# A change to a kernel

A Trainium2 kernel in Tile. Each change is traced through the code before it is run; then its result is given, and at the end why.

## The inputs

From the reference program:

~~~python
kernel_name = 'mk_flamingo_gated_d4_seqx_r8_0dbdb7'
~~~

The reference program's inputs, by name, type and shape:

~~~text
x: float32 [2, 256, 256]
ctx_2048: float32 [2, 512, 256]
mask_BxS2_bk0: bool [2, 512]
g_xattn: float32 [4]
g_ffn: float32 [4]
L0_ffn_W_up: float32 [1024, 256]
L0_ffn_W_gate: float32 [1024, 256]
L0_ffn_W_down: float32 [256, 1024]
L1_xattn_Wq: float32 [256, 2048]
L1_xattn_Wk: float32 [256, 2048]
L1_xattn_Wv: float32 [256, 2048]
L1_xattn_Wo: float32 [2048, 256]
L1_ffn_w_gate_up: float32 [2048, 256]
L1_ffn_w_down: float32 [256, 1024]
L2_xattn_Wq: float32 [256, 256]
L2_xattn_Wg: float32 [256, 256]
L2_xattn_bg: float32 [256]
L2_xattn_Wkv: float32 [512, 256]
L2_xattn_Wo: float32 [256, 256]
L2_ffn_router_w: float32 [256, 8]
L2_ffn_gate_w: float32 [8, 256, 512]
L2_ffn_up_w: float32 [8, 256, 512]
L2_ffn_down_w: float32 [8, 512, 256]
L3_ffn_router: float32 [256, 8]
L3_ffn_w_up_gate: float32 [8, 256, 352]
L3_ffn_w_down: float32 [8, 176, 256]
L3_ffn_shared_w_up_gate: float32 [256, 1408]
L3_ffn_shared_w_down: float32 [704, 256]
~~~

## The kernel

This version passes the check below. Parts that the changes do not touch are left out, as marked.

~~~python
from collections import deque
from contextlib import ExitStack
from functools import partial
import concourse.bass as bass
import concourse.tile as tile
from concourse import mybir
from concourse.masks import make_identity
from concourse._compat import with_exitstack
F32 = mybir.dt.float32
F32R = mybir.dt.float32r
I32 = mybir.dt.int32
U8 = mybir.dt.uint8
AF = mybir.ActivationFunctionType
ALU = mybir.AluOpType
AX = mybir.AxisListType
P = 128
NT = 4
D = 256
T = NT * P
B = 2
M = 512
E = 8
# ... lines 23 to 28 left out
CAP = 160
J = 704
JCH = [(i * P, min(P, J - i * P)) for i in range(6)]
FCH = [(i * P, P) for i in range(8)]
# ... lines 33 to 35 left out
def flamingo(ctx: ExitStack, tc: tile.TileContext, a: dict, out: bass.AP):
    nc = tc.nc
    def pool(name, bufs, space=None):
# ... lines 39 to 41 left out
    q4 = pool("q4", Q4)
# ... lines 43 to 45 left out
    ps_acc = pool("ps_acc", 2, bass.MemoryType.PSUM)
    x = const.tile([P, NT, D], F32, name="x")
    ctx_nat = const.tile([P, B, 2, 2 * D], F32, name="ctx_nat")
    ctxT = const.tile([P, B, 2, M], F32, name="ctxT")
# ... lines 50 to 86 left out
    router3 = const.tile([P, 2, E], F32, name="router3")
    nc.sync.dma_start(router3, a["router3"].rearrange("(k p) e -> p k e", p=P))
# ... lines 89 to 96 left out
    before = const.tile([P, P], F32R, name="before")
# ... lines 98 to 112 left out
    for e in range(E):
        nc.gpsimd.memset(rev[:, :, e : e + 1], float(E - e))
    base3 = const.tile([P, NT, E], F32, name="base3")
    for e in range(E):
        last_const = nc.gpsimd.memset(base3[:, :, e : e + 1], float(CAP * e))
    dram = pool("slots", 1, bass.MemoryType.DRAM)
    xg = dram.tile([E * CAP, D], F32, name="xg")
    og = dram.tile([E * CAP, D], F32, name="og")
# ... lines 121 to 144 left out
    line, pool_line, pe_line = [], [], []
    def inline(i, line=line):
        if line:
            if line[-1] is not None:
                behind(i, line[-1], "in the order of the text")
            line[:] = [i]
        return i
    def norm_stats(n):
        st = small.tile([P, 6], F32, tag="st", name="st", bufs=4)
        mv = small.tile([P, 2], F32, tag="mv", name="mv", bufs=4)
        rstd = small.tile([P, 1], F32, tag="rstd", name="rstd", bufs=4)
        inline(nc.vector.bn_stats(st, x[:, n, :]))
        inline(nc.vector.bn_aggr(mv, st))
        inline(nc.gpsimd.tensor_tensor(rstd, mv[:, 1:2], eps_ln, ALU.add), pool_line)
        inline(nc.gpsimd.tensor_tensor(rstd, rstd, less_half, ALU.pow), pool_line)
        return mv[:, 0:1], rstd
    def norm_apply(n, xn, stats):
        inline(nc.vector.tensor_scalar(xn[:, n, :], x[:, n, :], *stats, ALU.subtract, ALU.mult))
    def norm_tiles(take, xn=None):
        ready = 0 if xn is None else NT
        if xn is None:
            xn = q4.tile([P, NT, D], F32, tag="q4", name="xn")
        for n in range(NT):
            if not ready:
                norm_apply(n, xn, norm_stats(n))
            tr = ps_tr.tile([P, 2, P], F32, tag="tr", name="tr")
            for k in range(2):
                inline(nc.tensor.transpose(tr[:, k, :], xn[:, n, k * P : (k + 1) * P], ident), pe_line)
            take(n, tr)
        return xn
    def tokens(t, n):
        return t[:, n // 2, :, n % 2 * P : (n % 2 + 1) * P]
    def batch(t, k, ts=slice(0, T)):
        return t[:, ts.start // 256 : ts.stop // 256, k, :]
    def normed_T(keep=False):
        xT = q4.tile([P, B, 2, 256], F32, tag="q4", name="xT")
        xn = norm_tiles(lambda n, tr: nc.scalar.copy(tokens(xT, n), tr))
        return (xn, xT) if keep else xT
    def by_batch(chunks, split=2):
        for b in range(B):
            for ci in range(split):
                yield ci, chunks[ci], slice(b * 256, (b + 1) * 256)
        for ci in range(split, len(chunks)):
            yield ci, chunks[ci], slice(0, T)
    def mm(shape=None):
        return ps_mm.tile(shape or [P, 512], F32, tag="mm", name="mm")
    def chain(dst, pairs):
        for i, (lhsT, rhs) in enumerate(pairs):
            inline(nc.tensor.matmul(dst, lhsT=lhsT, rhs=rhs, start=(i == 0), stop=(i == len(pairs) - 1)), pe_line)
    def add_to_x(n, acc, scalar, cols=slice(0, D)):
        return inline(nc.vector.scalar_tensor_tensor(x[:, n, cols], acc, scalar, x[:, n, cols], ALU.mult, ALU.add))
    def softmax_rows(scores, total):
        nmax = small.tile([P, 1], F32, tag="nmax", name="nmax")
        nc.vector.reduce_max(nmax, scores, axis=AX.X, negate=True)
        pr = q2.tile([P, M], F32, tag="q2", name="prob")
        nc.scalar.activation(pr, scores, AF.Exp, bias=nmax, accum_out=total)
        return pr
    silus = []
# ... lines 203 to 209 stand in the diff
                ps[ci] = mm(), mm()
            pa, pb = ps[ci]
            for w, p in ((act_w, pa), (lin_w, pb)):
                chain(p[:sz, ts], [(w(k, off, sz), batch(xT, k, ts)) for k in range(2)])
            if ts.stop == T:
# ... lines 215 to 220 stand in the diff
            chain(acc, [(hT[ci // 2][:sz, ci % 2, n * P : (n + 1) * P], w(ci, sz)) for ci, (_, sz) in enumerate(chunks)])
            add_to_x(n, acc, scalar(n))
    signs, scales, bounds, parts = [], [], [], []
    def ternary_sum(w):
        part = small.tile([P, 1], F32, tag="tq", name="tq_part")
        inline(nc.vector.tensor_reduce(part, w, AX.X, ALU.add, apply_absolute_value=True))
        parts.append(part)
    def ternary_scale(tot):
        i = nc.tensor.matmul(tot, lhsT=ones, rhs=parts[len(scales)], start=True, stop=True)
        sc = small.tile([P, 3], F32, tag="tq_sc", name="tq_sc", bufs=3)
        inline(nc.vector.tensor_scalar(sc[:, 0:1], tot, 1.0 / (1024 * D), 1e-8, ALU.mult, ALU.add))
        inline(nc.vector.tensor_scalar_mul(sc[:, 1:2], sc[:, 0:1], 0.5))
        inline(nc.vector.tensor_scalar_mul(sc[:, 2:3], sc[:, 0:1], -0.5))
        scales.append(sc[:, 0:1])
        bounds.append(sc)
        return i
    below = deque()
    def ternary_below(w):
        for i in range(2):
            wi, sc = l0_w[w][:, i * 1024 : (i + 1) * 1024], bounds[w]
            t = q4.tile([P, 1024], F32, tag="q4", name="tern")
            inline(nc.gpsimd.tensor_scalar(t, wi, sc[:, 2:3], None, ALU.is_lt), pool_line)
            below.append((wi, sc, t))
    def ternary_signs():
        for _ in range(2):
            wi, sc, t = below.popleft()
            signs.append(q4.tile([P, 1024], F32R, tag="q4", name="signs"))
            inline(nc.vector.scalar_tensor_tensor(signs[-1], wi, sc[:, 1:2], t, ALU.is_gt, ALU.subtract))
    def halves(hi, lo, v):
        top = q2.tile([P, T], F32, tag="q2", name="top")
# ... lines 251 to 257 left out
    xn = q4.tile([P, NT, D], F32, tag="q4", name="xn")
# ... lines 259 to 261 left out
    line.append(None)
# ... lines 263 to 268 left out
    for i in range(2):
        inline(nc.vector.reduce_sum(par[:, i : i + 1], same_head[:, i::2, 0], axis=AX.X))
# ... lines 271 to 280 left out
    def queries(tiles, stats):
        for n, st in zip(tiles, stats):
            norm_apply(n, xn, st)
            for i in range(2):
                inline(nc.vector.tensor_scalar(qm[:, n, i, :], xn[:, n, :], par[:, i : i + 1], 0.25, ALU.mult, ALU.mult))
# ... lines 286 to 289 left out
    for b in range(B):
# ... lines 291 to 301 left out
    def l0_scores(n, i, half):
        b, hf = n // 2, n % 2
        ps = [ps_l0.tile([P, 2, D], F32, tag="s0", name="s0") for _ in range(4)]
# ... lines 305 to 310 left out
        es = [q2.tile([P, 2, D], F32, tag="q2", name="e0") for _ in range(4)]
        for j in range(4):
            exps.append(nc.scalar.activation(es[j], ps[j], AF.Exp))
        return es
    def l0_values(n, i, half, es, acc):
        b, hf = n // 2, n % 2
        for k in range(2):
            c = 2 * half + k
            for j in range(4):
                in_turn(nc.tensor.matmul(acc[32 * j : 32 * j + 32, :], lhsT=vo[:, b, c, 4 * hf + j, i, :],
                                         rhs=es[j][:, k, :], start=(c == 0), stop=(c == 3)))
    def l0_join(i, acc, mixed):
        for m in range(2):
# ... lines 324 to 326 left out
            else:
                inline(nc.vector.scalar_tensor_tensor(mixed[:, m, :], acc, ours, mixed[:, m, :], ALU.mult, ALU.add))
    def l0_exchange(mixed, scale=False, end=False):
        p = ps_acc.tile([P, 2, D], F32, tag="acc", name="den") if end else ps_l0.tile([P, 2, D], F32, tag="s0", name="den")
# ... lines 331 to 341 left out
    xn0 = q4.tile([P, NT, D], F32, tag="q4", name="xn")
    mixed, acc, es, stats = {}, {}, {}, {}
    for s in range(18):
        n = s // 4
        if s < 16:
            es[s] = l0_scores(n, s // 2 % 2, s % 2)
        if 1 <= s <= 16:
            m, i, half = (s - 1) // 4, (s - 1) // 2 % 2, (s - 1) % 2
            if half == 0:
                acc[m, i] = ps_acc.tile([P, D], F32, tag="acc", name="acc")
            l0_values(m, i, half, es.pop(s - 1), acc[m, i])
# ... lines 353 to 361 left out
        if s % 4 == 2 and s < 16:
            mixed[n] = q2.tile([P, 2, D], F32, tag="q2", name="mixed")
            l0_join(0, acc[n, 0], mixed[n])
            if n == 0:
                queries([2, 3], [norm_stats(m) for m in (2, 3)])
            else:
                ternary_signs()
            if n:
                norm_apply(n - 1, xn0, stats[n - 1])
# ... lines 371 to 374 left out
        if s % 4 == 1 and s > 1:
            den = l0_exchange(mixed[n - 1], n == 2, n == 4)
            l0_finish(n - 1, den, mixed[n - 1])
            stats[n - 1] = norm_stats(n - 1)
            if n < 3:
                ternary_below(n)
    norm_apply(3, xn0, stats[3])
    line.clear()
    pool_line.clear()
    l0_psum.close()
    ps_mm = pool("ps_mm", 4, bass.MemoryType.PSUM)
    ps_tr = pool("ps_tr", 2, bass.MemoryType.PSUM)
    HD = 128
    def l1_values_of(g):
        v = slab[:, 8 + 2 * (g % 2) : 10 + 2 * (g % 2), :].rearrange("p s (m c) -> p (s m) c", m=4)
        for mt in range(8):
            p = mm()
# ... lines 392 to 395 left out
    def l1_keys_of(h):
        kT = q4.tile([P, B * M], F32, tag="q4", name="kT")
        for b in range(B):
            p = mm()
            chain(p, [(l1_w[h // 4][1][:, k, (h % 4) * HD : (h % 4 + 1) * HD], ctxT[:, b, k, :])
                      for k in range(2)])
            nc.scalar.copy(kT[:, b * M : (b + 1) * M], p)
        return kT
    v_next = l1_values_of(0)
    def transposed(pr, dst, view=None):
        tr = ps_tr.tile([P, 4, P], F32, tag="tr", name="tr")
        for c in range(4):
            inline(nc.tensor.transpose(tr[:, c, :], pr[:, c * P : (c + 1) * P] if view is None else view(pr, c), ident), pe_line)
        evict(dst, tr)
    def dense_ffn(layer, act, lin, dn):
        xT = normed_T()
        aw = act.rearrange("p (k e) -> p k e", k=2)
# ... lines 413 to 419 stand in the diff
        def split(n, tr):
            top = q1.tile([P, 2, P], F32, tag="q1", name="topx")
            nc.vector.tensor_scalar(top.bitcast(I32), tr.bitcast(I32), -4096, None, ALU.bitwise_and)
            nc.scalar.copy(tokens(xs[0], n), top)
            nc.vector.tensor_sub(tokens(xs[1], n), tr, top)
        norm_tiles(split, xn0)
        s2 = small.tile([P, 1], F32, tag="s2", name="s2", bufs=1)
        nc.vector.tensor_mul(s2, scales[1], scales[2])
        nc.vector.tensor_mul(s2, s2, gf(0))
        outs = [ps_acc.tile([P, T], F32, tag="acc", name="outT") for _ in range(2)]
        def l0_down(c, h):
            w = signs[4 + c // 4].rearrange("p (c d) -> p c d", d=D)[:, c % 4, :]
            for dh in range(2):
                for i in range(2):
                    nc.tensor.matmul(outs[dh], lhsT=w[:, dh * P : (dh + 1) * P], rhs=h[:, i, :],
                                     start=(c == 0 and i == 0), stop=(c == 7 and i == 1))
        ps = {}
        for c, _, ts in by_batch(FCH):
            if c not in ps:
                ps[c] = mm(), mm()
            for w, p in zip((0, 2), ps[c]):
                chain(p[:, ts], [(signs[w + k][:, c * P : (c + 1) * P], batch(h, k, ts)) for k in range(2) for h in xs])
            if ts.stop == T:
                s = q2.tile([P, T], F32, tag="q2", name="silu")
                nc.scalar.activation(s, ps[c][0], AF.Silu, scale=scales[0])
                nc.vector.tensor_mul(s, s, ps[c][1])
                h = q4.tile([P, 2, T], F32R, tag="q4", name="hT")
# ... lines 447 to 449 left out
        for dh in range(2):
            p = outs[dh]
            o = q2.tile([P, T], F32, tag="q2", name="o0")
# ... lines 453 to 457 left out
            nc.vector.scalar_tensor_tensor(cols, tr, s2, cols, ALU.mult, ALU.add)
# ... lines 459 to 461 left out
    xT = normed_T()
    def l1_scores(b, qT, kT):
        cols = slice(b * 256, (b + 1) * 256)
        es = []
        for half in range(2):
            s = mm([P, 2, D])
# ... lines 468 to 472 left out
            es.append(e)
        t = q2.tile([P, 2, D], F32, tag="q2", name="t1")
        nc.vector.tensor_add(t, es[0], es[1])
        nc.vector.tensor_add(t[:, 0, :], t[:, 0, :], t[:, 1, :])
        return es, t
    def l1_attend(b, hl, v, es, t, oT):
        acc = ps_acc.tile([P, 2, D], F32, tag="acc", name="acc")
        chain(acc[:, 0, :], [(v[:, b * 4 + c, hl * HD : (hl + 1) * HD], es[c // 2][:, c % 2, :]) for c in range(4)])
# ... lines 481 to 486 left out
    def l1_out(g, oTs):
        wo = l1_w[g][3]
        for n in range(NT):
            acc = ps_acc.tile([P, D], F32, tag="acc", name="acc")
# ... lines 491 to 497 left out
    for g in range(4):
        v, oTs = v_next, []
        for hl in range(4):
            h = 4 * g + hl
            kT = keys.popleft()
            qT = q2.tile([P, T], F32, tag="q2", name="qT")
            p = mm()
            chain(p, [(l1_w[g][0][:, k, hl * HD : (hl + 1) * HD], batch(xT, k)) for k in range(2)])
            nc.scalar.activation(qT, p, AF.Copy, scale=HD ** -0.5)
            oT = q2.tile([P, T], F32, tag="q2", name="oT")
            oTs.append(oT)
            for b in range(B):
                es, t = l1_scores(b, qT, kT)
                later(lambda b=b, hl=hl, v=v, es=es, t=t, oT=oT: l1_attend(b, hl, v, es, t, oT), 1)
# ... lines 512 to 521 left out
    iota = q4.tile([P, SL], F32, tag="q4", name="iota")
    iota_i = q4.tile([P, SL], I32, tag="q4", name="iota_i")
# ... lines 524 to 532 left out
    near1 = small.tile([P, E], F32, tag="near", name="near", bufs=1)
    far = small.tile([P, E], F32, tag="far", name="far", bufs=1)
    nc.vector.tensor_copy(near1, iota[:, 1:512:64])
    nc.vector.tensor_scalar(far, near1, -1.0, 449.0, ALU.mult, ALU.add)
# ... lines 537 to 545 left out
    nc.gpsimd.dma_start(xg.rearrange("(g p) d -> p g d", p=P), zero.unsqueeze(1).to_broadcast([P, E * CAP // P, D]))
# ... lines 547 to 553 left out
    k2 = [q4.tile([P, 4, D], F32, tag="q4", name="k2") for _ in range(B)]
    v2 = [q4.tile([P, 3, 2, P + 1], F32, tag="q4", name="v2") for _ in range(3)]
    for t in v2:
        nc.gpsimd.memset(t[:, :, :, P : P + 1], 1.0)
    kv = q2.tile([P, B, 2, P], F32, tag="q2", name="kv")
    ks = small.tile([P, B, 2, 8], F32, tag="ks2", name="ks2", bufs=1)
    for t in (line, pe_line):
# ... lines 561 to 566 left out
    def positives(dst, z, t):
        inline(nc.vector.scalar_tensor_tensor(dst, z, 0.0, t, ALU.max, ALU.add))
    def keys2(mt):
        p = mm()
# ... lines 571 to 576 left out
    def products2(w, b):
        p = mm([P, 2, 256])
# ... lines 579 to 581 left out
    gate2 = q4.tile([P, 2, T], F32, tag="q4", name="gate2")
# ... lines 583 to 587 left out
    def summary2(b):
        for dh in range(2):
            p = ps_acc.tile([P, D], F32, tag="acc", name="acc")
# ... lines 591 to 595 left out
            inline(nc.vector.scalar_tensor_tensor(kv[:, b, dh, :], p[:, 0:P], 0.5, same_flat, ALU.mult, ALU.mult))
    def sums2(b):
        den = ps_acc.tile([P, 2, 2, 8], F32, tag="acc", name="den2")
# ... lines 599 to 601 left out
        num = mm([P, 2, 256])
# ... lines 603 to 610 left out
    def gated2(b, num):
        for i in range(2):
            g = gate2[:, :, (2 * b + i) * P : (2 * b + i + 1) * P]
            inline(nc.vector.scalar_tensor_tensor(g, g, 1.0, num[:, :, i * P : (i + 1) * P], ALU.add, ALU.mult))
    def spread2(wide_r):
        rs = ps_tr.tile([P, 2, 2, P], F32, tag="tr", name="tr")
        for i in range(2):
            for dh in range(2):
                inline(nc.tensor.transpose(rs[:, i, dh, :], wide_r[:, i, dh * P : (dh + 1) * P], ident), pe_line)
# ... lines 620 to 624 left out
    def out2(n):
        acc = ps_acc.tile([P, D], F32, tag="acc", name="acc")
        chain(acc, [(gate2[:, dh, n * P : (n + 1) * P], woT2[:, dh, :]) for dh in range(2)])
        add_to_x(n, acc, gx(2))
    xn = q4.tile([P, NT, D], F32, tag="q4", name="xn")
    for n in range(NT - 1):
        norm_apply(n, xn, norm_stats(n))
    last = norm_stats(NT - 1)
    dst0, z0 = keys2(0)
    t0 = negatives(z0)
    norm_apply(NT - 1, xn, last)
    positives(dst0, z0, t0)
    whole_keys2(1)
    xT = q4.tile([P, B, 2, 256], F32, tag="q4", name="xT")
    norm_tiles(lambda n, tr: nc.scalar.copy(tokens(xT, n), tr), xn)
    qry2 = q4.tile([P, B, 2, 256], F32, tag="q4", name="qry2")
    zs = [products2(wq2, b) for b in range(B)]
    ts = [negatives(z) for z in zs]
    for b in range(B):
        positives(qry2[:, b], zs[b], ts[b])
# ... lines 645 to 656 left out
    xn = q4.tile([P, NT, D], F32, tag="q4", name="xn")
    stats2 = [norm_stats(n) for n in range(2)]
    whole_keys2(7)
    for n in range(2):
        norm_apply(n, xn, stats2[n])
    gates2(1)
    summary2(1)
    xT = q4.tile([P, B, 2, 256], F32, tag="q4", name="xT")
    lgt = mm([P, NT, E])
    def logits2(n):
        tr = ps_tr.tile([P, 2, P], F32, tag="tr", name="tr")
        for k in range(2):
            inline(nc.tensor.transpose(tr[:, k, :], xn[:, n, k * P : (k + 1) * P], ident), pe_line)
        nc.scalar.copy(tokens(xT, n), tr)
        return lambda: chain(lgt[:, n, :], [(tokens(xT, n)[:, k, :], router2[:, k, :]) for k in range(2)])
    xh = q4.tile([P, NT, D], F32R, tag="q4", name="xh")
    xl = q4.tile([P, NT, D], F32R, tag="q4", name="xl")
# ... lines 674 to 678 left out
    rest = [logits2(n) for n in range(2)]
    num, wide_r = sums2(1)
    gated2(1, num)
    for n in range(2):
        halves2(n)
    for fn in rest:
        fn()
    scaled2(1, spread2(wide_r))
    stats2 = []
    for n in (2, 3):
        out2(n)
        stats2.append(norm_stats(n))
    for n in (2, 3):
        norm_apply(n, xn, stats2[n - 2])
    rest = [logits2(n) for n in (2, 3)]
# ... lines 694 to 704 stand in the diff
        for i in range(1, NT):
            inline(nc.tensor.matmul(p[:, i:, :], lhsT=ones_r, rhs=hot[:, 0 : NT - i, :], start=False, stop=(i == NT - 1)),
                   pe_line)
        return p
    def rtile(shape=(P, NT, E), dtype=F32):
        return small.tile(list(shape), dtype, tag=f"r{len(shape)}", name="route", bufs=12)
    def wide(t):
        return t.unsqueeze(2).to_broadcast([P, NT, E])
    def first_max(scores):
        m, s = rtile((P, NT)), rtile((P, NT))
        hot = rtile()
        inline(nc.vector.reduce_max(m, scores, axis=AX.X))
        inline(nc.vector.tensor_tensor(hot, scores, wide(m), ALU.is_equal))
        inline(nc.vector.tensor_mul(hot, hot, rev))
        inline(nc.vector.reduce_max(s, hot, axis=AX.X))
        first = rtile(dtype=F32R)
        inline(nc.vector.tensor_tensor(first, hot, wide(s), ALU.is_equal))
        return m, first
    prob = rtile()
    last = nc.scalar.activation(prob, lgt, AF.Exp, scale=-1.0)
# ... lines 725 to 727 left out
    top, hot = first_max(prob)
# ... lines 729 to 732 left out
    place = ranks(hot)
    counts = mm([P, NT, E])
    chain(counts, [(ones_r, hot)])
    hot = hot.bitcast(F32)
# ... lines 737 to 742 left out
    inline(nc.vector.tensor_tensor(u, place, near1.unsqueeze(1).to_broadcast([P, NT, E]), ALU.add))
    inline(nc.vector.scalar_tensor_tensor(t, place, 64.0, hot, ALU.is_lt, ALU.mult))
    inline(nc.vector.tensor_mul(v, t, u))
    early = rtile((P, NT))
    inline(nc.vector.reduce_sum(early, v, axis=AX.X))
    inline(nc.vector.tensor_scalar_add(early, early, -1.0))
    there = [q4.tile([P, SL], F32R, tag="q4", name="there") for _ in range(NT)]
# ... lines 750 to 755 left out
    inline(nc.vector.reduce_sum(count, counts.rearrange("p n e -> p e n"), axis=AX.X))
    inline(nc.vector.tensor_tensor(steps, count.unsqueeze(2).to_broadcast([P, E, 14]),
                                   iota[:, 64:512:BLK].unsqueeze(1).to_broadcast([P, E, 14]), ALU.is_gt))
    inline(nc.vector.reduce_sum(nb, steps, axis=AX.X))
    cum = q1.tile([P, E, E], F32, tag="q1", name="cum")
    inline(nc.vector.tensor_tensor(cum, upto, nb.unsqueeze(1).to_broadcast([P, E, E]), ALU.mult))
    inline(nc.vector.reduce_sum(end, cum, axis=AX.X))
    inline(nc.vector.tensor_sub(nb, end, nb))
    inline(nc.vector.scalar_tensor_tensor(nb, nb, float(BLK), far, ALU.mult, ALU.add))
    inline(nc.vector.tensor_scalar(t, place, 64.0, None, ALU.is_ge))
    inline(nc.vector.tensor_tensor(t, t, nb.unsqueeze(1).to_broadcast([P, NT, E]), ALU.mult))
    inline(nc.vector.tensor_add(t, t, u))
    inline(nc.vector.tensor_mul(t, t, hot))
    slot = rtile((P, NT))
    inline(nc.vector.reduce_sum(slot, t, axis=AX.X))
# ... lines 771 to 777 left out
    inline(nc.vector.reduce_sum(owner, ended, axis=AX.X))
    owner_i = small.tile([P, E], I32, tag="owner_i", name="owner_i", bufs=1)
    inline(nc.vector.tensor_scalar(owner_i, owner, float(E - 1), None, ALU.min))
    _, owners = nc.values_load_multi_w_load_instructions(
        owner_i[0:1, :], engines=[mybir.EngineType.SP], min_val=0, max_val=E - 1,
        skip_runtime_bounds_check_because="a count, cut at 7")
    xsT = [q4.tile([P, SL], F32, tag="q4", name="xsT") for _ in range(2)]
    for k in range(2):
        p = mm()
# ... lines 787 to 789 left out
    inline(nc.vector.tensor_tensor(diag, ident.unsqueeze(1).to_broadcast([P, NT, P]),
                                   slot.unsqueeze(2).to_broadcast([P, NT, P]), ALU.mult))
# ... lines 792 to 794 left out
    line.clear()
    row = q2.tile([P, T], F32, tag="q2", name="row")
    def second_rows():
        p = mm([P, 2, SL - 512])
# ... lines 799 to 802 left out
        p = mm()
# ... lines 804 to 807 left out
    def l2_up(q):
        pa, pb = mm(), mm()
        for w, ps in ((0, pa), (1, pb)):
            for k in range(2):
                for j in range(4):
                    inline(nc.tensor.matmul(ps[j * BLK : (j + 1) * BLK, :],
                                            lhsT=xsT[k][:, (4 * q + j) * BLK : (4 * q + j + 1) * BLK],
                                            rhs=gu2[:, home(q, j), w, k, :], start=(k == 0), stop=(k == 1)), pe_line)
# ... lines 816 to 818 left out
        s = q2.tile([P, T], F32, tag="q2", name="silu")
        nc.scalar.activation(s, pa, AF.Silu)
        h = q2.tile([P, T], F32, tag="q2", name="h2")
        nc.vector.tensor_mul(h, s, pb)
        return h
    def l2_turn(h):
        hT = q2.tile([P, 4, P], F32, tag="q2", name="hT2")
        transposed(h, hT)
        return hT
    def l2_down(q, hT):
        acc = ps_tr.tile([P, D], F32, tag="tr", name="acc2")
        for c in range(4):
            for j in range(4):
                inline(nc.tensor.matmul(acc[j * BLK : (j + 1) * BLK, :], lhsT=hT[:, c, j * BLK : (j + 1) * BLK],
                                        rhs=dn2[:, home(q, j), c, :], start=(c == 0), stop=(c == 3)), pe_line)
# ... lines 834 to 843 left out
    def l2_mask(q):
        back = q2.tile([P, T], F32R, tag="q2", name="back")
        nc.vector.tensor_scalar(back, row, own[:, q : q + 1], None, ALU.is_equal)
        return back
    def l2_back(q, o, back, y):
        for n in range(NT):
            for i in range(2):
                inline(nc.tensor.matmul(y[n // 2][:, n % 2, :], lhsT=back[:, n * P : (n + 1) * P], rhs=o[:, i, :],
                                        start=(q == 0 and n % 2 == 0 and i == 0),
                                        stop=(q == QUADS - 1 and n % 2 == 1 and i == 1)), pe_line)
    y = [ps_acc.tile([P, 2, D], F32, tag="acc", name="y2") for _ in range(2)]
    hTs, os, backs = {}, {}, {}
    for q in range(QUADS + 2):
        if q < QUADS:
            h = l2_up(q)
        if q == 4:
            sh = [load(4 + k, f"l3_sh{k}") for k in range(2)]
# ... lines 861 to 873 left out
    pe_line.clear()
    shd = slab[:, 0, 0 : 6 * D].rearrange("p (c d) -> p c d", d=D)
    nc.sync.dma_start(shd[:, 0:5, :], a["l3_shd"][0 : 5 * P, :].rearrange("(c p) d -> p c d", p=P))
    nc.sync.dma_start(shd[0:64, 5, :], a["l3_shd"][5 * P : J, :])
    fill = small.tile([P, 2 * B, 2], F32, tag="fill3", name="fill3", bufs=1)
    named = small.tile([P, 8], F32, tag="named", name="named", bufs=1)
    nc.gpsimd.tensor_copy(named, mask_u8)
    nc.gpsimd.tensor_scalar(fill.rearrange("p h r -> p (h r)"), named, -1.0, 1e30, ALU.add, ALU.mult)
    none = const.tile([P, B], F32, name="none")
    p = ps_tr.tile([P, B, 4], F32, tag="tr", name="tr")
    nc.tensor.matmul(p.rearrange("p b c -> p (b c)"), lhsT=ones, rhs=named, start=True, stop=True)
    nc.vector.reduce_sum(none, p, axis=AX.X)
    nc.vector.tensor_scalar(none, none, 0.0, None, ALU.is_le)
    for t in (line, pe_line):
        t.append(None)
    xn = q4.tile([P, NT, D], F32, tag="q4", name="xn")
    xT = q4.tile([P, B, 2, 256], F32, tag="q4", name="xT")
    ctxT_rows3 = ctxT.rearrange("p b k (h i r) -> p b k h i r", h=2, r=2)
    stats3, es3 = {}, {}
    def l3_stats(n):
        add_to_x(n, y[n // 2][:, n % 2, :], c2[:, n : n + 1])
        stats3[n] = norm_stats(n)
    def l3_turned(n):
        tr = ps_tr.tile([P, 2, P], F32, tag="tr", name="tr")
        for k in range(2):
            inline(nc.tensor.transpose(tr[:, k, :], xn[:, n, k * P : (k + 1) * P], ident), pe_line)
        nc.scalar.copy(tokens(xT, n), tr)
    def l3_scores(b, ps, ts):
        for hf in range(2):
            for r in range(2):
                chain(ps[hf][:, r, ts], [(ctxT_rows3[:, b, k, hf, :, r], xT[:, b, k, ts]) for k in range(2)])
    def l3_exps(b, ps):
        es = []
        for hf in range(2):
            e = q2.tile([P, 2, D], F32, tag="q2", name="e3")
            for r in range(2):
                nc.scalar.activation(e[:, r, :], ps[hf][:, r, :], AF.Exp, bias=fill[:, 2 * b + hf, r : r + 1], scale=1.0 / 16.0)
            es.append(e)
        t = q2.tile([P, 2, D], F32, tag="q2", name="t3")
        inline(nc.vector.tensor_add(t, es[0], es[1]))
        inline(nc.vector.tensor_add(t[:, 0, :], t[:, 0, :], t[:, 1, :]))
        return es, t
    def l3_sums(b, t):
# ... lines 917 to 919 left out
        d, r = (small.tile([P, 2], F32, tag="d3", name="d3", bufs=4) for _ in range(2))
        inline(nc.vector.tensor_scalar(d, den, none[:, b : b + 1], None, ALU.add))
# ... lines 922 to 927 left out
    def l3_values(n, es, g):
        acc = ps_acc.tile([P, D], F32, tag="acc", name="acc")
        chain(acc, [(es[hf][:, r, n % 2 * P : (n % 2 + 1) * P], ctx_nat[:, n // 2, hf, r * D : (r + 1) * D])
                    for hf in range(2) for r in range(2)])
        add_to_x(n, acc, g[:, n % 2 : n % 2 + 1])
    ps3 = [[mm([P, 2, D]) for _ in range(2)] for _ in range(B)]
    l3_stats(0)
    l3_stats(1)
    norm_apply(0, xn, stats3[0])
    l3_stats(2)
    norm_apply(1, xn, stats3[1])
    l3_stats(3)
    norm_apply(2, xn, stats3[2])
    norm_apply(3, xn, stats3[3])
    for n in range(2):
        l3_turned(n)
        l3_scores(0, ps3[0], slice(n * P, (n + 1) * P))
# ... lines 945 to 988 stand in the diff
            i = nc.gpsimd.indirect_dma_start(
                out=xg, out_offset=bass.IndirectOffsetOnAxis(ap=goes[:, k, n : n + 1], axis=0),
                in_=xn[:, n, :], in_offset=None, bounds_check=E * CAP - 1, oob_is_err=False)
# ... lines 992 to 999 stand in the diff
    nc.vector.tensor_scalar_add(w1, w2_, 1.0)
    nc.vector.reciprocal(w1, w1)
    nc.vector.tensor_mul(w2_, w2_, w1)
    for k, w in enumerate((w1, w2_)):
        nc.vector.tensor_mul(kept[:, k, :], kept[:, k, :], w)
    nc.vector.tensor_scalar_mul(kept, kept, gf(3))
    xgT = slab[:, 1:3, 0 : E * CAP]
    xg_rows = xg.rearrange("(g r p) d -> g p r d", p=P, r=2)
    for g in range(5):
        t = q2.tile([P, 2, D], F32, tag="q2", name="xg_sb")
        back = nc.sync.dma_start(t, xg_rows[g])
        for i in sent:
            tc.add_manual_dep(back.ins, i.ins.name, mybir.DependencyInfo(mybir.DependencyClass.Sync, mybir.DependencyReason.DATA),
                              reason="rows of every scatter are read")
        tr = ps_tr.tile([P, 4, P], F32, tag="tr", name="tr")
# ... lines 1015 to 1018 left out
    def l3_hidden(e):
        gu = gu3[e // 2].rearrange("p (e k i) -> p e k i", e=2, k=2)[:, e % 2]
        cols = slice(e * CAP, (e + 1) * CAP)
        pa, pb = mm([88, 2, CAP]), mm([88, 2, CAP])
# ... lines 1023 to 1025 left out
        s = q2.tile([88, 2, CAP], F32, tag="q2", name="silu3")
        nc.scalar.activation(s, pa, AF.Silu)
        hT = q2.tile([88, 2, CAP], F32, tag="q2", name="hT3")
        nc.vector.tensor_mul(hT, s, pb)
        return hT
    def l3_down(e, hT):
        dw = dn3[e // 4].rearrange("p (e c d) -> p e c d", e=4, d=D)[:, e % 4]
        acc = ps_acc.tile([80, 2, D], F32, tag="acc", name="acc")
        for h in range(2):
            chain(acc[:, h, :], [(hT[:, c, h * 80 : h * 80 + 80], dw[:, c, :]) for c in range(2)])
        o = q2.tile([80, 2, D], F32, tag="q2", name="o3")
        evict(o, acc)
        nc.sync.dma_start(og[e * CAP : (e + 1) * CAP, :].rearrange("(h p) d -> p h d", p=80), o)
    for e in range(E):
        hT = l3_hidden(e)
        later(lambda e=e, hT=hT: l3_down(e, hT), 1)
    flush()
    down(hS, JCH, lambda c, s: shd[:s, c, :], lambda n: gf(3))
    for n in range(NT):
        o = q2.tile([P, 2, D], F32, tag="q2", name="o3g")
        for k in range(2):
            nc.gpsimd.indirect_dma_start(
                out=o[:, k, :], out_offset=None, in_=og,
                in_offset=bass.IndirectOffsetOnAxis(ap=slots[:, k, n : n + 1], axis=0))
        for k in range(2):
            add_to_x(n, o[:, k, :], kept[:, k, n : n + 1])
        nc.sync.dma_start(out[n * P : (n + 1) * P, :], x[:, n, :])
    off = small.tile([P, 2], F32, tag="off", name="off", bufs=1)
    nc.vector.tensor_reduce(off[:, 0:1], all_t, AX.X, ALU.max)
    nc.vector.reciprocal(off[:, 0:1], off[:, 0:1])
    nc.vector.tensor_reduce(off[:, 1:2], all_r, AX.X, ALU.max)
# ... lines 1057 to 1060 left out
    good = ps_acc.tile([P, D], F32, tag="acc", name="good")
    nc.tensor.matmul(good[:, 0:1], lhsT=ones, rhs=off[:, 0:1], start=True, stop=True)
    bad = small.tile([P, 1], I32, tag="bad", name="bad", bufs=1)
    nc.vector.tensor_scalar(bad, good[:, 0:1], float(P), None, ALU.is_lt)
    return nc.values_load(bad[0:1, 0:1], min_val=0, max_val=1, skip_runtime_bounds_check_because="a comparison's result is 0 or 1")
@with_exitstack
def general(ctx: ExitStack, tc: tile.TileContext, a: dict, out: bass.AP):
    nc = tc.nc
    def pool(name, bufs, space=None):
# ... lines 1070 to 1077 left out
    ps_mm = pool("ps_mm", 4, bass.MemoryType.PSUM)
    ps_tr = pool("ps_tr", 2, bass.MemoryType.PSUM)
    ps_acc = pool("ps_acc", 2, bass.MemoryType.PSUM)
    x = const.tile([P, NT, D], F32, name="x")
    nc.sync.dma_start(x, a["x"].rearrange("(n p) d -> p n d", p=P))
    ctx_nat = const.tile([P, B, 2, 2 * D], F32, name="ctx_nat")
# ... lines 1084 to 1087 left out
    ctxT = const.tile([P, 2, B * M], F32, name="ctxT")
# ... lines 1089 to 1092 left out
    mask_words = const.tile([P, B * M // 4], I32, name="mask_words")
# ... lines 1094 to 1099 left out
    router3 = const.tile([P, 2, E], F32, name="router3")
    nc.scalar.dma_start(router3, a["router3"].rearrange("(k p) e -> p k e", p=P))
# ... lines 1102 to 1109 left out
    tiles, finished = {}, set()
    def load_more():
        while len(tiles) < len(order):
# ... lines 1113 to 1122 left out
            if nm == "l3_shd":
                w = wpool.tile([P, 6, D], F32, tag="w", name=nm)
                nc.sync.dma_start(w[:, 0:5, :], a[nm][0 : 5 * P, :].rearrange("(c p) d -> p c d", p=P))
                nc.sync.dma_start(w[0:64, 5, :], a[nm][5 * P : J, :])
# ... lines 1127 to 1139 left out
    before = const.tile([P, P], F32, name="before")
# ... lines 1141 to 1150 left out
    for i in range(2):
        nc.vector.reduce_sum(par[:, i : i + 1], same_head[:, i::2, 0], axis=AX.X)
# ... lines 1153 to 1156 left out
    for e in range(E):
        nc.gpsimd.memset(rev[:, :, e : e + 1], float(E - e))
# ... lines 1159 to 1179 left out
    def layernorm():
# ... lines 1181 to 1183 left out
        xn = xnp.tile([P, NT, D], F32, tag="xn", name="xn", bufs=1)
# ... lines 1185 to 1189 left out
        for n in range(NT):
            nc.vector.tensor_scalar(xn[:, n, :], x[:, n, :], mv[:, n, 0:1], rstd[:, n : n + 1],
                                    ALU.subtract, ALU.mult)
        return xn
    def normed_T():
        xn = layernorm()
        xT = xnp.tile([P, 2, T], F32, tag="xT", name="xT")
        for k in range(2):
            tr = ps_tr.tile([P, NT, P], F32, tag="tr", name="tr")
            for n in range(NT):
                nc.tensor.transpose(tr[:, n, :], xn[:, n, k * P : (k + 1) * P], ident)
            evict(xT[:, k, :], tr.rearrange("p n t -> p (n t)"))
        return xT
    def mm(shape=None):
        return ps_mm.tile(shape or [P, 512], F32, tag="mm", name="mm")
    def chain(dst, pairs):
        for i, (lhsT, rhs) in enumerate(pairs):
            nc.tensor.matmul(dst, lhsT=lhsT, rhs=rhs, start=(i == 0), stop=(i == len(pairs) - 1))
    def add_to_x(n, acc, scalar, cols=slice(0, D)):
        nc.vector.scalar_tensor_tensor(x[:, n, cols], acc, scalar, x[:, n, cols], ALU.mult, ALU.add)
    def softmax_rows(scores, total):
        nmax = small.tile([P, 1], F32, tag="nmax", name="nmax")
        nc.vector.reduce_max(nmax, scores, axis=AX.X, negate=True)
# ... lines 1213 to 1215 left out
    def hidden(xT, chunks, act_w, lin_w, hT):
        for ci, (off, sz) in enumerate(chunks):
            pa, pb = mm(), mm()
            chain(pa[:sz, :], [(act_w(k, off, sz), xT[:, k, :]) for k in range(2)])
            chain(pb[:sz, :], [(lin_w(k, off, sz), xT[:, k, :]) for k in range(2)])
            s = work.tile([P, T], F32, tag="silu", name="silu", bufs=3)
            nc.scalar.activation(s[:sz, :], pa[:sz, :], AF.Silu)
            nc.vector.tensor_mul(hT[:sz, ci, :], s[:sz, :], pb[:sz, :])
    def down(hT, chunks, w, scalar):
        for n in range(NT):
            acc = ps_acc.tile([P, D], F32, tag="acc", name="acc")
            chain(acc, [(hT[:sz, ci, n * P : (n + 1) * P], w(ci, sz)) for ci, (_, sz) in enumerate(chunks)])
            add_to_x(n, acc, scalar(n))
    xn = layernorm()
# ... lines 1230 to 1263 left out
        nc.vector.tensor_reduce(part, w, AX.X, ALU.add, apply_absolute_value=True)
# ... lines 1265 to 1281 left out
            acc = ps_acc.tile([P, D], F32, tag="acc", name="acc")
# ... lines 1283 to 1289 left out
    def dense_ffn(layer, act, lin, dn):
        xT = normed_T()
        aw = tiles[act].rearrange("p (k e) -> p k e", k=2)
        lw = tiles[lin].rearrange("p (k e) -> p k e", k=2)
        dw = tiles[dn].rearrange("p (c d) -> p c d", d=D)
        hT = big.tile([P, 8, T], F32, tag="big", name="hT")
# ... lines 1296 to 1318 left out
    xT = normed_T()
# ... lines 1320 to 1330 left out
        acc = ps_acc.tile([P, D], F32, tag="acc", name="acc")
# ... lines 1332 to 1336 left out
            acc = ps_acc.tile([P, D], F32, tag="acc", name="acc")
# ... lines 1338 to 1390 left out
            p = ps_acc.tile([P, D], F32, tag="acc", name="acc")
# ... lines 1392 to 1397 left out
    xT = normed_T()
# ... lines 1399 to 1420 left out
        acc = ps_acc.tile([P, D], F32, tag="acc", name="acc")
# ... lines 1422 to 1424 left out
    def router_logits(xT, router):
        p = ps_acc.tile([P, NT, E], F32, tag="acc", name="acc")
        for n in range(NT):
            chain(p[:, n, :], [(xT[:, k, n * P : (n + 1) * P], router[:, k, :]) for k in range(2)])
        return p
# ... lines 1430 to 1433 left out
    def first_max(scores):
        m, s = rtile((P, NT)), rtile((P, NT))
        hot = rtile()
        nc.vector.reduce_max(m, scores, axis=AX.X)
        nc.vector.tensor_tensor(hot, scores, wide(m), ALU.is_equal)
        nc.vector.tensor_mul(hot, hot, rev)
        nc.vector.reduce_max(s, hot, axis=AX.X)
        nc.vector.tensor_tensor(hot, hot, wide(s), ALU.is_equal)
        return m, hot
    xT = normed_T()
# ... lines 1444 to 1448 left out
    top, hot = first_max(prob)
# ... lines 1450 to 1457 left out
    for e in range(E):
        gu = tiles[f"l2_gu{e}"].rearrange("p (w k i) -> p w k i", w=2, k=2)
        hT = big.tile([P, 4, T], F32, tag="big", name="hT2")
        hidden(xT, ICH2, lambda k, o, s, gu=gu: gu[:, 0, k, o : o + s], lambda k, o, s, gu=gu: gu[:, 1, k, o : o + s], hT)
# ... lines 1462 to 1469 left out
    nc.vector.reduce_max(gvalid, mask16, axis=AX.X)
    nc.vector.tensor_scalar(gvalid, gvalid, 16.0, gx(3), ALU.mult, ALU.mult)
    xT = normed_T()
# ... lines 1473 to 1489 left out
        acc = ps_acc.tile([P, D], F32, tag="acc", name="acc")
# ... lines 1491 to 1496 left out
    xT = normed_T()
    p = router_logits(xT, router3)
    hS = big.tile([P, 6, T], F32, tag="big", name="hS")
    sh = [tiles[f"l3_sh{k}"] for k in range(2)]
    hidden(xT, JCH, lambda k, o, s: sh[k][:, o : o + s], lambda k, o, s: sh[k][:, J + o : J + o + s], hS)
    lg = rtile()
    nc.vector.tensor_copy(lg, p)
    m1, hot1 = first_max(lg)
    rest = rtile()
# ... lines 1506 to 1508 left out
    m2, hot2 = first_max(rest)
# ... lines 1510 to 1515 left out
    sel = rtile()
    nc.vector.tensor_add(sel, hot1, hot2)
    place = ps_acc.tile([P, NT, E], F32, tag="acc", name="acc")
# ... lines 1519 to 1534 left out
    for e in range(E):
        gu = tiles[f"l3_gu{e // 2}"].rearrange("p (e k i) -> p e k i", e=2, k=2)[:, e % 2]
        hT = big.tile([88, 2, T], F32, tag="big", name="hT3")
        hidden(xT, ICH3, lambda k, o, s, gu=gu: gu[:, k, o : o + s], lambda k, o, s, gu=gu: gu[:, k, 176 + o : 176 + o + s], hT)
# ... lines 1539 to 1601 left out
~~~

## The check

Each version is built for the chip and then run in the instruction-level simulator with its race detector on. The run must end, and the outputs must be finite and agree with the reference within bounds. A version can fail by a data race, a semaphore race, a deadlock, NaN or inf, wrong values, a read of memory that it has not written, or a refusal by the build. The simulator fills memory that was never written with NaN and refuses most reads of bytes that still belong to an earlier tile. Tile gives a tile its slot at its first write; tiles of one tag take their slots in the order in which the code first writes them, while other ready work may be reordered; a deadlock over slots is found when the kernel is built.

## Change 1, to the kernel above

~~~diff
--- before.py
+++ after.py
@@ -203,7 +203,7 @@
     def load_table(fn, last, why):
         t = small.tile([P, 1], F32, tag="warm", name="warm", bufs=1)
         behind(nc.scalar.activation(t, eps_ln, fn), last, why)
-    def hidden(xT, chunks, act_w, lin_w, hT):
+    def hidden(xT, chunks, act_w, lin_w, hT, pause=lambda ci, b: False):
         ps = {}
         for ci, (off, sz), ts in by_batch(chunks):
             if ci not in ps:
@@ -215,6 +215,8 @@
                 s = q2.tile([P, T], F32, tag="q2", name="silu")
                 silus[:] = [nc.scalar.activation(s[:sz, :], pa[:sz, :], AF.Silu)]
                 nc.vector.tensor_mul(hT[ci // 2][:sz, ci % 2, :], s[:sz, :], pb[:sz, :])
+            if pause(ci, ts.stop // T):
+                yield
     def down(hT, chunks, w, scalar):
         for n in range(NT):
             acc = ps_acc.tile([P, D], F32, tag="acc", name="acc")
@@ -413,7 +415,8 @@
         lw = lin.rearrange("p (k e) -> p k e", k=2)
         dw = dn.rearrange("p (c d) -> p c d", d=D)
         hT = [q4.tile([P, 2, T], F32, tag="q4", name="hT") for _ in range(4)]
-        hidden(xT, FCH, lambda k, o, s: aw[:, k, o : o + s], lambda k, o, s: lw[:, k, o : o + s], hT)
+        for _ in hidden(xT, FCH, lambda k, o, s: aw[:, k, o : o + s], lambda k, o, s: lw[:, k, o : o + s], hT):
+            pass
         down(hT, FCH, lambda c, s: dw[:, c, :], lambda n: gf(layer))
     def ternary_ffn():
         xs = [q4.tile([P, B, 2, 256], F32R, tag="q4", name="xs") for _ in range(2)]
@@ -694,11 +697,6 @@
     for fn in rest:
         fn()
     load_dn2(3)
-    def router_logits(xT, router):
-        p = ps_acc.tile([P, NT, E], F32, tag="acc", name="acc")
-        for n in range(NT):
-            chain(p[:, n, :], [(tokens(xT, n)[:, k, :], router[:, k, :]) for k in range(2)])
-        return p
     def ranks(hot):
         p = ps_acc.tile([P, NT, E], F32, tag="acc", name="acc")
         inline(nc.tensor.matmul(p, lhsT=before, rhs=hot, start=True, stop=False), pe_line)
@@ -945,44 +943,68 @@
     for n in (2, 3):
         l3_turned(n)
     l3_scores(1, ps3[1], slice(0, 256))
+    es3 = [l3_exps(b, ps3[b]) for b in range(B)]
+    xn = q4.tile([P, NT, D], F32, tag="q4", name="xn")
+    xT = q4.tile([P, B, 2, 256], F32, tag="q4", name="xT")
+    def l3_logits(n):
+        chain(lgt[:, n, :], [(tokens(xT, n)[:, k, :], router3[:, k, :]) for k in range(2)])
     for b in range(B):
-        es, t = l3_exps(b, ps3[b])
+        es, t = es3[b]
         g = l3_sums(b, t)
         for n in (2 * b, 2 * b + 1):
             l3_values(n, es, g)
-    line.clear()
-    pe_line.clear()
-    xn, xT = normed_T(keep=True)
-    p = router_logits(xT, router3)
+            stats3[n] = norm_stats(n)
+            if n:
+                norm_apply(n - 1, xn, stats3[n - 1])
+            if n == 2:
+                for m in range(2):
+                    l3_turned(m)
+    norm_apply(3, xn, stats3[3])
+    lgt = ps_acc.tile([P, NT, E], F32, tag="acc", name="acc")
+    l3_logits(0)
+    l3_logits(1)
     lg = rtile()
-    nc.vector.tensor_copy(lg, p)
+    hS = [q4.tile([P, 2, T], F32, tag="q4", name="hS") for _ in range(3)]
+    def second_batch(ci, b):
+        if (ci, b) == (1, 0):
+            for n in (2, 3):
+                l3_turned(n)
+            for n in (2, 3):
+                l3_logits(n)
+            return True
+        return (ci, b) == (1, 1)
+    shared = hidden(xT, JCH, lambda k, o, s: sh[k][:, o : o + s], lambda k, o, s: sh[k][:, J + o : J + o + s], hS, second_batch)
+    next(shared)
+    next(shared)
+    inline(nc.vector.tensor_copy(lg, lgt))
     m1, hot1 = first_max(lg)
     hot1 = hot1.bitcast(F32)
     rest = rtile()
-    nc.vector.tensor_scalar(rest, hot1, -1.0, 1.0, ALU.mult, ALU.add)
-    nc.vector.tensor_mul(rest, rest, lg)
-    nc.vector.scalar_tensor_tensor(rest, hot1, -3.0e38, rest, ALU.mult, ALU.add)
+    inline(nc.vector.tensor_scalar(rest, hot1, -1.0, 1.0, ALU.mult, ALU.add))
+    inline(nc.vector.tensor_mul(rest, rest, lg))
+    inline(nc.vector.scalar_tensor_tensor(rest, hot1, -3.0e38, rest, ALU.mult, ALU.add))
     m2, hot2 = first_max(rest)
     hot2 = hot2.bitcast(F32)
     sel = rtile(dtype=F32R)
-    nc.vector.tensor_add(sel, hot1, hot2)
+    inline(nc.vector.tensor_add(sel, hot1, hot2))
     place = ranks(sel)
     near, fits = rtile(), rtile()
-    nc.vector.scalar_tensor_tensor(near, place, float(CAP - 1), base3, ALU.min, ALU.add)
-    nc.vector.tensor_scalar(fits, place, float(CAP), None, ALU.is_lt)
+    inline(nc.vector.scalar_tensor_tensor(near, place, float(CAP - 1), base3, ALU.min, ALU.add))
+    inline(nc.vector.tensor_scalar(fits, place, float(CAP), None, ALU.is_lt))
     slots = const.tile([P, 2, NT], I32, name="slots")
     goes = const.tile([P, 2, NT], I32, name="goes")
     kept = const.tile([P, 2, NT], F32, name="kept")
     for k, hot in enumerate((hot1, hot2)):
         t, s, g = rtile(), rtile((P, NT)), rtile((P, NT))
-        nc.vector.tensor_mul(t, hot, near)
-        nc.vector.reduce_sum(s, t, axis=AX.X)
-        nc.vector.tensor_copy(slots[:, k, :], s)
+        inline(nc.vector.tensor_mul(t, hot, near))
+        inline(nc.vector.reduce_sum(s, t, axis=AX.X))
+        inline(nc.vector.tensor_copy(slots[:, k, :], s))
         t = rtile()
-        nc.vector.tensor_mul(t, hot, fits)
-        nc.vector.reduce_sum(kept[:, k, :], t, axis=AX.X)
-        nc.vector.scalar_tensor_tensor(g, kept[:, k, :], -4096.0, s, ALU.mult, ALU.add)
-        nc.vector.tensor_scalar_add(goes[:, k, :], g, 4096.0)
+        inline(nc.vector.tensor_mul(t, hot, fits))
+        inline(nc.vector.reduce_sum(kept[:, k, :], t, axis=AX.X))
+        inline(nc.vector.scalar_tensor_tensor(g, kept[:, k, :], -4096.0, s, ALU.mult, ALU.add))
+        inline(nc.vector.tensor_scalar_add(goes[:, k, :], g, 4096.0))
+    line.clear()
     sent = []
     for n in range(NT):
         for k in range(2):
@@ -992,8 +1014,9 @@
             for other in sent:
                 tc.declare_no_dep(i.ins, other.ins, reason="disjoint rows")
             sent.append(i)
-    hS = [q4.tile([P, 2, T], F32, tag="q4", name="hS") for _ in range(3)]
-    hidden(xT, JCH, lambda k, o, s: sh[k][:, o : o + s], lambda k, o, s: sh[k][:, J + o : J + o + s], hS)
+    for _ in shared:
+        pass
+    pe_line.clear()
     w1, w2_ = rtile((P, NT)), rtile((P, NT))
     nc.vector.tensor_sub(w2_, m2, m1)
     nc.scalar.activation(w2_, w2_, AF.Exp)
~~~

### Trace

1. The hunks in order.
 - `hidden` becomes a generator with a `pause` callback. Its `mm` banks, `q2` silu and `hT` writes are unaltered.
 - `dense_ffn` drains that generator with a `for`.
 - `router_logits` (one `acc` bank) is removed.
 - Layer 3: exps of both batches come first (`q2`), with a new `xn` and `xT` (`q4`). Layernorm is woven into the value loop (`st`/`mv`/`rstd`, bufs=4). `lgt` goes into `ps_acc`, and `hS` is allocated earlier.
 - The shared FFN is split by two `next` calls. The routing vector ops go through `inline`, and `line.clear()` and `pe_line.clear()` move later.
 - The drain of `shared` replaces the plain call after the scatters.

2. Generator semantics. A `hidden` call whose result is not iterated would do nothing. The printed calls in `flamingo` are `for _ in hidden(...)` in `dense_ffn` and `shared = hidden(...)`, followed by two `next` and `for _ in shared: pass`. `general` defines its own `hidden`. With the default pause returning False, `dense_ffn` emits everything on its first pull. All printed calls are consumed.

3. Pause points. JCH has 6 chunks, the last of them (640, 64). `by_batch` with split=2 yields (0, 0:256), (1, 0:256), (0, 256:512), (1, 256:512), then ci 2 to 5 with 0:512. `ts.stop // T` is 256//512=0 for the first two and 1 for the rest. The first `next` runs ci 0 and 1 on batch 0, calls `second_batch(1, 0)` and yields. The second `next` runs ci 0 and 1 on batch 1 and yields at (1,1). The final drain runs ci 2, 3, 4, 5. No chunk is missed, and neither `next` reaches StopIteration.

4. Is batch 1 of `xT` written before it is read? `batch(xT, k, 256:512)` reads `xT[:, 1:2, k, :]`. Its writers are `l3_turned(2)` and `l3_turned(3)`, called inside `second_batch` before the first yield, so before the second `next`. Batch 0 is written by `l3_turned(0)` and `l3_turned(1)` at n == 2. The first trip n=0 runs stats only, n=1 applies row 0, n=2 applies row 1 and then turns 0 and 1, n=3 applies row 2, and `norm_apply(3, ...)` follows the loop. Every transposed `xn` row therefore has an earlier writer.

5. Names. `l3_turned` closes over `xn` and `xT`, which are rebound after the last `l3_scores`. The old scores thus used the old tile and the later turns use the new one. `hidden` receives the new `xT` as an argument, and the scatter reads `in_=xn[:, n, :]`, the new one. `lgt` was layer 2's `mm` tile; the `rest` lambdas over it ran earlier, and it is assigned anew before `l3_logits(0)`. `es3` changes from dict to list and is indexed by b.

6. Values. `norm_stats(n)` follows `l3_values(n)`, whose last line is `add_to_x(n, acc, ...)`, so each row is normalised after attention is complete on it. `down(hS...)` adds to x only much later. The normalised data equal what `normed_T` produced.

7. PSUM `acc`, two slots. Both y tiles are read by `l3_stats` before any value chain. The accs of n=2 and n=3 are each freed by `add_to_x` before `lgt` is needed in text order. `lgt` is then held until the copy into `lg`, and `place` takes the other slot. The shared `hidden` uses no `acc`. Where `l3_sums` puts `den` is left out, but it precedes `lgt`. No cycle appears.

8. PSUM `mm`, four slots. The four `ps3` banks are all read by the exps ahead of the loop. `hidden` opens ps[0] and ps[1], which is exactly four banks, and holds them across the first yield. Does `second_batch` request an `mm` bank? It uses `tr` and the already open `lgt`, so no. `ranks` uses `ps_acc`. ci 2 needs ps[0] freed by the Silu and `nc.vector.tensor_mul(hT...)`, emitted during the second `next`, and that vector op is outside `line`. This closes.

9. Accumulate bits. The Trainium skill's PSUM page says a first matmul clears the written bits of the whole 2 KiB bank over its quadrants, but not the data. In `lgt`, each `chain` of two matmuls starts and finishes before the next column group starts, and hidden matmuls in between go to other banks. In pa, the 0:256 group is complete before the 256:512 group starts. No open partial sum is cut, since `pe_line` keeps text order.

10. Could the longer ordering chains form a cycle? PE order: values(0..2), turns 0 and 1, values(3), logits 0 and 1, hidden batch 0, turns 2 and 3, logits 2 and 3, hidden batch 1, ranks, ci 2 to 5. DVE order: add/stats/apply by n, `norm_apply(3)`, copy of `lg`, first_max, sel, `near`, and so on. The copy needs logits 3, which needs turn 3, which needs `norm_apply(3)`, earlier in the DVE order. `ranks` needs `sel`, and `near` needs ranks. Each cross edge points backward in text. The pow ops go to `pool_line`; the newly inlined ops are all `nc.vector`, so `line` stays on one engine.

11. `q2` now holds two `e3` and one `t3` per batch, six tiles, before batch 0 is consumed. Would a small Q2 deadlock? t3 of batch 1 precedes `l3_sums(0)` in `line`, and six slots would hold both batches at once. Q2 is on a left-out line. In layer 0, four `e0` tiles are requested for step s before the values of s-1 read their four, and in layer 1 four oT tiles live beside qT and two t tiles. That points to more than six, though it does not prove it.

12. `q4` and small tags. The new `xn`, `xT` and three `hS` make five tiles, the same set as before; the old xn and xT have had their last readers. xn is first written before xT, in allocation order, then `hS`. `mv`/`rstd` with bufs=4: new n=0 reuses a slot whose `norm_apply` has already been emitted. For `r3`, the allocation sequence is unaltered: `lg` is still first. Thirteen r3 tiles by the second `t` of k=1 mean that a freed slot is reused; `lg` was last read earlier, by the product into `rest`.

13. Operands. `tensor_copy(lg, lgt)` takes one PSUM input into SBUF on VectorE. `scalar_tensor_tensor(near, place, ..., base3)` has one PSUM input. No Pool op touches PSUM. The scatter dependencies, `declare_no_dep` and the read-back `add_manual_dep` loop over `sent` remain.

14. Weighing: no printed line yields a race, an unwritten read, a wrong value or a certain cycle. The riskiest new access is batch 1's read of `xT` in the resumed generator, closed by `l3_turned(n)` inside `second_batch` before its `return True`. The residual risk is a slot deadlock in `q2` or in the unprinted part of `l3_sums`. The forecast is that the version should pass.

Verdict before the run: it passes the check (chance of passing: 84 in 100).

### Result

The version passed the check.

## Why change 1 passed

A near version deadlocked:

~~~text
DeadlockException: Deadlock detected!
Tile mm_3619 (needed by I-3622, InstMatmult from kernel.py::193) is waiting for a slot of tag 'mm' (without tag= or offset=, a tile's tag is its name) of pool 'ps_mm' (bufs=4); all of that tag's slots are held by lgt_3517, mm_3612, mm_3613, mm_3618.
If the tiles on a line above must be live at the same time, raise bufs= for their tag or give some of them another tag.
  line 1619, in kernel: with tile.TileContext(nc) as tc:
~~~

From that version to this one:

~~~diff
--- before.py
+++ after.py
@@ -947,5 +947,4 @@
     xn = q4.tile([P, NT, D], F32, tag="q4", name="xn")
     xT = q4.tile([P, B, 2, 256], F32, tag="q4", name="xT")
-    lgt = ps_mm.tile([P, NT, E], F32, tag="mm", name="lgt")
     def l3_logits(n):
         chain(lgt[:, n, :], [(tokens(xT, n)[:, k, :], router3[:, k, :]) for k in range(2)])
@@ -962,4 +961,5 @@
                     l3_turned(m)
     norm_apply(3, xn, stats3[3])
+    lgt = ps_acc.tile([P, NT, E], F32, tag="acc", name="acc")
     l3_logits(0)
     l3_logits(1)
~~~

The place most easily broken is the bank that holds the router logits while the shared FFN is paused. `hidden` opens `ps[ci] = mm(), mm()` for chunks 0 and 1 before either reaches `ts.stop == T`, so four `mm` tiles are live across the first yield, and `ps_mm` has 4 slots. `lgt` must be live at the same time: `second_batch` calls `l3_logits(n)` for rows 2 and 3 only after chunk (1, 0), and the copy into `lg` follows the second `next(shared)`.

The line that keeps it right is `lgt = ps_acc.tile([P, NT, E], F32, tag="acc", name="acc")`, printed after `norm_apply(3, xn, stats3[3])`. It needs one of the two `acc` slots, after the last `l3_values` tile in the text; `ranks` takes the other.

In the near version `lgt` came from `ps_mm` with tag `mm`. The message names the holders: `lgt_3517`, `mm_3612`, `mm_3613`, `mm_3618`, with `mm_3619` waiting. That is `lgt` plus three of the four hidden tiles. The fourth could not get a slot. `lgt` is released only after logits that stand later in `pe_line`, so Tile found the cycle at build. The rule of slots per tag comes from the message.

On a chip. No chip run of this version is shown, and a pass in the simulator leaves that open.

The trace in hindsight. The forecast was right. Steps 7 and 8 decided it: "exactly four banks" held across the first yield, with `lgt` in `ps_acc`. Step 6 holds: `add_to_x(n, acc, ...)` precedes `norm_stats(n)`.

Step 12 holds at "Thirteen r3 tiles by the second `t` of k=1": from `lg` the three-dimensional tiles are `lg`, two in each `first_max`, `rest`, `sel`, `near`, `fits`, and two `t` per k, which is thirteen, so that count stands, and "the allocation sequence is unaltered" also holds.

Step 11 rested on the left-out Q2 line, and step 7 on the left-out start of `l3_sums`; the result settles both doubts about a slot deadlock.

To carry over. When work is paused midway so that other matmuls run in between, count the PSUM tiles of each tag live at the pause, the long-lived result among them, against that tag's `bufs`.
